# A change to a kernel

A Trainium2 kernel in raw Bass. Each change is traced through the code before it is run; then its result is given, and at the end why.

## The inputs

From the reference program:

~~~python
kernel_name = 'mk_gnn_resnorm_d2_gnn_r8_5ea9e6'
~~~

The reference program's inputs, by name, type and shape:

~~~text
x: float32 [12500, 64]
src: int32 [400000]
dst: int32 [400000]
L0_gnn_W: float32 [64, 128]
L0_gnn_b: float32 [64]
L0_gnn_gamma: float32 [64]
L0_gnn_beta: float32 [64]
L1_gnn_Ws1: float32 [64, 64]
L1_gnn_Wd1: float32 [64, 64]
L1_gnn_as1: float32 [2, 32]
L1_gnn_ad1: float32 [2, 32]
L1_gnn_b1: float32 [64]
L1_gnn_Ws2: float32 [64, 64]
L1_gnn_Wd2: float32 [64, 64]
L1_gnn_as2: float32 [2, 32]
L1_gnn_ad2: float32 [2, 32]
L1_gnn_b2: float32 [64]
L1_gnn_Ws3: float32 [64, 64]
L1_gnn_Wd3: float32 [64, 64]
L1_gnn_as3: float32 [2, 32]
L1_gnn_ad3: float32 [2, 32]
L1_gnn_b3: float32 [64]
~~~

## The kernel

This version passes the check below. Parts that the changes do not touch are left out, as marked.

~~~python
from contextlib import ExitStack
import numpy as np
import concourse.bass as bass
from concourse import mybir
P = 128
N, E, C, H, CH = 12500, 400000, 64, 2, 32
EPP = E // P
J = 25
SLOTS = 5
ITER = EPP // (J * SLOTS)
JI = J * SLOTS
CHUNKS = EPP // J
NPP = 98
NPAD = NPP * P
LASTN = N - (P - 1) * NPP
GN = 7
GROUPS = NPP // GN
PAIRS = GROUPS // 2
ROW = C + 4
SW = H * (CH + 1)
J1 = J + 1
QB, QS = 11, 3
QN = QB * QS
BL = 125
BPP = EPP // BL
LAYERS = 3
BIG = 3.0e38
TINY = 1.0e-30
BN_EPS, LN_EPS = 1e-5, 1e-5
SLOPE0, SLOPE1 = 0.3, 0.2
ONE_STEP = J * 16
def build(nc, x, src, dst, W0, b0, gamma, beta, Ws, Wd, a_s, a_d, bias, out):
    f32, i32, bf16 = mybir.dt.float32, mybir.dt.int32, mybir.dt.bfloat16
    ALU, ACT, AX = mybir.AluOpType, mybir.ActivationFunctionType, mybir.AxisListType.X
    ctx = ExitStack()
    with ctx:
        def sb(name, shape, dt=f32):
            return ctx.enter_context(nc.sbuf_tensor(name, shape, dt))
        def ps(name, shape):
            return ctx.enter_context(nc.psum_tensor(name, shape, f32))
        def sem(name):
            return ctx.enter_context(nc.semaphore(name))
        def dram(name, shape, dt=f32):
            return nc.dram_tensor(name, shape, dt, kind="Internal").ap()
# ... lines 45 to 49 left out
        msgs = dram("msgs", (CHUNKS, P, C * J))
        src_ids = sb("src_ids", [P, EPP + JI], i32)
        keep = sb("keep", [P, EPP])
        reset = sb("reset", [P, EPP])
        feats_pad = sb("feats_pad", [P, (NPP + GN) * C])
        rows = sb("rows", [P, SLOTS * J * ROW])
        ring_ids = sb("ring_ids", [P, JI], i32)
        X = sb("X", [P, SW * J1])
        F = sb("F", [P, SW * J1])
        S = sb("S", [P, SW * J1])
# ... lines 60 to 66 left out
        exps = sb("exps", [P, 2, H, J])
        alpha_raw = sb("alpha_raw", [P, JI, 2])
        alpha_e = sb("alpha_e", [P, H, JI + 1])
        node_rows = sb("node_rows", [P, 2, GN * ROW])
        feats = feats_pad[:, 0:NPP * C].rearrange("p (n c) -> p n c", c=C)
# ... lines 72 to 116 left out
        before = sb("before", [P, 1])
        hist = sb("hist", [P, NPP + 1])
        query = sb("query", [P, NPP + 1 + QN])
        count = sb("count", [P, NPP + 1])
        qi = sb("qi", [P, NPP + 1 + QN], i32)
        blk = sb("blk", [P, NPP + 1 + QN])
        cnt = sb("cnt", [P, QB])
        blk_i = sb("blk_i", [P, QN], i32)
        step_i = sb("step_i", [P, P], i32)
        owner, within = sb("owner", [P, BPP]), sb("within", [P, BPP])
# ... lines 127 to 133 left out
        pexp = sb("pexp", [P, 2, SW])
        dst_i = rows[:, 0:EPP].bitcast(i32)
        D = rows[:, EPP:2 * EPP]
        got = [rows[:, a:a + QB * BL].bitcast(i32).rearrange("p (q k) -> p q k", k=BL)
               for a in (0, QB * BL, 2 * EPP)]
        got_f = X[:, 0:QB * BL].rearrange("p (q k) -> p q k", k=BL)
        cmp_b = ein[:, 0:QB * BL].rearrange("p (q k) -> p q k", k=BL)
        hot_p = F[:, :].bitcast(bf16)[:, 0:BPP * P].rearrange("p (t q) -> p t q", q=P)
        hot_i = S[:, :].bitcast(bf16)[:, 0:BPP * NPP].rearrange("p (t i) -> p t i", i=NPP)
        wide = ein[:, :], X[:, :]
        slot_rows = rows[:, :].rearrange("p (s j r) -> p s j r", s=SLOTS, r=ROW)
        CW = SW * J1
        X2, F2, S2 = (rows[:, n * CW:(n + 1) * CW] for n in range(3))
        stage2 = rows[:, 3 * CW:3 * CW + J * ROW].rearrange("p (j r) -> p j r", r=ROW)
        in2 = rows[:, 3 * CW + J * ROW:3 * CW + J * ROW + C * J]
        conv_in, conv_u = (ein[:, :], in2), (z[:, :], z2[:, :])
        conv_x, conv_f, conv_s = (X[:, :], X2), (F[:, :], F2), (S[:, :], S2)
        conv_st = (stage_rows[:, :, :], stage2)
        X4 = X[:, :].rearrange("p (h c j) -> p h c j", h=H, j=J1)
        F4 = F[:, :].rearrange("p (h c j) -> p h c j", h=H, j=J1)
        S3 = S[:, :].rearrange("p (c j) -> p c j", j=J1)
        X3 = X[:, :].rearrange("p (c j) -> p c j", j=J1)
        F3 = F[:, :].rearrange("p (c j) -> p c j", j=J1)
        z3 = z[:, :].rearrange("p (c j) -> p c j", j=J)
        z23 = z2[:, :].rearrange("p (c j) -> p c j", j=J)
        ein_jc = ein[:, :].rearrange("p (j c) -> p j c", c=C)
        node4 = [node_rows[:, k, :].rearrange("p (n r) -> p n r", r=ROW) for k in range(2)]
        tst = [tstage[:, k, :].rearrange("p (n r) -> p n r", r=ROW) for k in range(2)]
        ast = [astage[:, k, :].rearrange("p (n r) -> p n r", r=C) for k in range(2)]
        pT = ps("pT", [P, 2, 512])
        pP = ps("pP", [P, 3, 512])
        conv_p6 = pP[:, 0:2, 0:3 * (ROW + C)].rearrange("p m (n r) -> p m n r", n=3)
        pR = ps("pR", [P, 512])
        pB = ps("pB", [P, 512])
        pS = ps("pS", [P, 512])
        in_dst, in_prev, in_src, in_x, in_w0, in_w = (
            sem(n) for n in ("in_dst", "in_prev", "in_src", "in_x", "in_w0", "in_w"))
        zero_filled = sem("zero_filled")
        searched = [sem(f"searched{k}") for k in range(QS)]
        table_written = [sem(f"table_written{k}") for k in range(2)]
        starts_scattered = [sem(f"starts_scattered{k}") for k in range(2)]
        firsts_gathered, firsts_written = sem("firsts_gathered"), sem("firsts_written")
        conv_gathered = [sem(f"conv_gathered{k}") for k in range(SLOTS)]
        gat_gathered = [sem(f"gat_gathered{k}") for k in range(SLOTS)]
        ein_loaded, msgs_stored = sem("ein_loaded"), sem("msgs_stored")
        sums_stored = [sem(f"sums_stored{k}") for k in range(2)]
        msgs_loaded = [sem(f"msgs_loaded{k}") for k in range(2)]
        terms_loaded = [sem(f"terms_loaded{k}") for k in range(2)]
        terms_scattered = [sem(f"terms_scattered{k}") for k in range(2)]
        alpha_loaded = sem("alpha_loaded")
        nodes_fetched = [sem(f"nodes_fetched{k}") for k in range(2)]
        patch_gathered, patch_scattered = sem("patch_gathered"), sem("patch_scattered")
        out_stored = sem("out_stored")
        zeros_ready, consts_ready, clears_done, conv_ready = (
            sem(n) for n in ("zeros_ready", "consts_ready", "clears_done", "conv_ready"))
        w0_T, w0_ready, wcat_ready = sem("w0_T"), sem("w0_ready"), sem("wcat_ready")
        hot_ready, hist_ready, totals_ready, before_ready = (
            sem(n) for n in ("hot_ready", "hist_ready", "totals_ready", "before_ready"))
        search_ready, ids_ready = sem("search_ready"), sem("ids_ready")
        flag_ready, flag_T = sem("flag_ready"), sem("flag_T")
        pool_turn = sem("pool_turn")
        sp_turn, act_turn, pe_turn, dve_turn = (sem(n) for n in ("sp_turn", "act_turn", "pe_turn", "dve_turn"))
        h_ready, h_T, hT_ready, projected, staged = (
            sem(n) for n in ("h_ready", "h_T", "hT_ready", "projected", "staged"))
        stage_free = [sem(f"stage_free{k}") for k in range(2)]
        slot_ready = sem("slot_ready")
        ein_free, X_ready, X_free, z_ready, z_free = (
            sem(n) for n in ("ein_free", "X_ready", "X_free", "z_ready", "z_free"))
        stat_ready, stat_summed = sem("stat_ready"), sem("stat_summed")
        var_ready, dev_ready = sem("var_ready"), sem("dev_ready")
        bn_ready, bn_done, shifted, conv_u_free, conv_F, conv_sum, starts_ready, search_done = (
            sem(n) for n in ("bn_ready", "bn_done", "shifted", "conv_u_free", "conv_F", "conv_sum", "starts_ready",
                            "search_done"))
        rows_staged, sums_free = sem("rows_staged"), sem("sums_free")
# ... lines 208 to 215 left out
        PARTS = ((0, 112), (112, P - 1))
        table_p = table.rearrange("(p i) r -> p i r", i=NPP)
        dterm_p = dst_term.rearrange("(p i) r -> p i r", i=NPP)
        sums_p = sums.rearrange("(p j) r -> p j r", j=EPP)
        convd_p = conv_dst[0:E, :].rearrange("(p j) r -> p (j r)", j=EPP)
        gatd_p = gat_dst[0:E, :].rearrange("(p j) r -> p j r", j=EPP)
        dst_p = dst.rearrange("(p j) -> p j", j=EPP)
        dst_blocks = dst.rearrange("(b k) -> b k", k=BL)
        block = ctx.enter_context(nc.Block())
        @block.sync
        def _(sp):
            def held(s, v):
                sp.wait_ge(s, v)
                sp.sem_inc(sp_turn, 1)
            sp.dma_start(dst_i, dst_p).then_inc(in_dst, 16)
            sp.wait_ge(clears_done, 1)
            with nc.allow_non_contiguous_dma(reason="one id per partition"):
                sp.dma_start(prev_i[1:P, :], dst_p[0:P - 1, EPP - 1:EPP]).then_inc(in_prev, 16)
            for lo, hi in PARTS:
                sp.dma_start(feats[lo:hi, :, :], x_p[lo:hi, :, :]).then_inc(in_x, 16)
            sp.dma_start(feats[P - 1:P, 0:LASTN, :], x[(P - 1) * NPP:N, :].rearrange("(a i) c -> a i c", a=1)).then_inc(in_x, 16)
            sp.dma_start(w0[:, :], W0).then_inc(in_w0, 16)
            for t, v in ((b0b, b0), (gammab, gamma), (betab, beta)):
                sp.dma_start(t[:, :], v.partition_broadcast(P)).then_inc(in_w0, 16)
            sp.dma_start(src_ids[:, 0:EPP], src.rearrange("(p j) -> p j", j=EPP)).then_inc(in_src, 16)
            sp.dma_start(src_ids[:, EPP:EPP + JI], src.rearrange("(p j) -> p j", j=EPP)[:, 0:JI]).then_inc(in_src, 16)
            for l in range(LAYERS):
                sp.dma_start(ws[:, l, :], Ws[l]).then_inc(in_w, 16)
                sp.dma_start(wd[:, l, :], Wd[l]).then_inc(in_w, 16)
                sp.dma_start(asb[:, l, :], a_s[l].rearrange("h c -> (h c)").partition_broadcast(C)).then_inc(in_w, 16)
                sp.dma_start(adb[:, l, :], a_d[l].rearrange("h c -> (h c)").partition_broadcast(C)).then_inc(in_w, 16)
                sp.dma_start(biasb[:, l, :], bias[l].partition_broadcast(P)).then_inc(in_w, 16)
            for k in range(2):
                sp.sem_inc(stage_free[k], 1)
            sp.sem_inc(z_free, 1)
            sp.sem_inc(sums_free, 2)
            sp.sem_inc(alpha_free, 1)
            def write_table(stage, h0):
                with sp.Fori(0, PAIRS) as it:
                    for k in range(2):
                        held(staged, 2 * (h0 + it) + k + 2)
                        sp.dma_start(table_p[:, bass.ds((2 * it + k) * GN, GN), :], tst[k]).then_inc(table_written[k], 16)
                        if stage == 0:
                            sp.dma_start(dterm_p[:, bass.ds((2 * it + k) * GN, GN), :], ast[k]).then_inc(table_written[k], 16)
                    for k in range(2):
                        done = h0 + it + 1
                        held(table_written[k], 32 * (it + 1) if stage == 0 else 16 * (done + PAIRS))
                        if stage > 0:
                            held(starts_scattered[k], 16 * GN * (done - PAIRS))
                        sp.sem_inc(stage_free[k], 1)
            write_table(0, 0)
            def load_terms(it, k):
                sp.dma_start(ast[k], dterm_p[:, bass.ds((2 * it + k) * GN, GN), :]).then_inc(terms_loaded[k], 16)
            for k in range(2):
                load_terms(0, k)
            with sp.Fori(1, PAIRS) as it:
                for k in range(2):
                    held(terms_scattered[k], 16 * GN * it)
                    load_terms(it, k)
            sp.wait_ge(firsts_gathered, 16)
            for k in range(2):
                sp.wait_ge(terms_scattered[k], 16 * GN * PAIRS)
            sp.dma_start(convd_p[:, 0:C], first_rows[:, 0:C]).then_inc(firsts_written, 16)
            sp.wait_ge(firsts_written, 16)
            with sp.Fori(0, CHUNKS) as c:
                held(ein_free, c + 1)
                sp.dma_start(ein[:, :], convd_p[:, bass.ds(c * (J * C), J * C)]).then_inc(ein_loaded, 16)
                held(z_ready, c + 1)
                sp.dma_start(msgs[bass.ds(c, 1), :, :].rearrange("a p n -> (a p) n"), z[:, :]).then_inc(msgs_stored, 16)
                held(msgs_stored, 16 * (c + 1))
                sp.sem_inc(z_free, 1)
            def load_msgs(c, k):
                sp.dma_start(conv_in[k], msgs[bass.ds(c, 1), :, :].rearrange("a p n -> (a p) n")).then_inc(msgs_loaded[k], 16)
            def store_sums(K, row0, k):
                held(rows_staged, K + 3)
                sp.dma_start(sums_p[:, bass.ds(row0, J), :], conv_st[k]).then_inc(sums_stored[k], 16)
            def sums_are_stored(k, uses):
                held(sums_stored[k], 16 * uses)
                sp.sem_inc(sums_free, 1)
            def conv_step(c, k, more):
                if more:
                    held(shifted, c + 1)
                    load_msgs(c + 2, k)
                store_sums(c, c * J, k)
            load_msgs(0, 0)
            sp.wait_ge(conv_ready, 1)
            load_msgs(1, 1)
            conv_step(0, 0, True)
            with sp.Fori(0, CHUNKS // 2 - 1) as it:
                conv_step(2 * it + 1, 1, True)
                sums_are_stored(0, it + 1)
# ... lines 307 to 313 left out
            def gat_layer(L):
                write_table(1, (L + 1) * PAIRS)
                held(firsts_gathered, 16 * (L + 2))
                with nc.allow_non_contiguous_dma(reason="two values per partition"):
                    sp.dma_start(gatd_p[:, 0:1, :].rearrange("p a r -> p (a r)"), first_rows[:, C + 2:ROW]).then_inc(firsts_written, 16)
                held(firsts_written, 16 * (L + 2))
                with sp.Fori(0, ITER) as it:
                    held(alpha_free, L * ITER + it + 1)
                    sp.dma_start(alpha_raw[:, :, :], gatd_p[:, bass.ds(it * JI, JI), :]).then_inc(alpha_loaded, 16)
                    for b in range(SLOTS):
                        K = (L + 1) * CHUNKS + it * SLOTS + b
                        store_sums(K, it * JI + b * J, 0)
                        sums_are_stored(0, K + 1 - CHUNKS // 2)
            with sp.Fori(0, LAYERS) as L:
                gat_layer(L)
            half = NPP // 2
            for n, (a, b) in enumerate(((0, half), (half, NPP))):
                sp.wait_ge(out_ready, (n + 1) * GROUPS // 2)
                for lo, hi in PARTS:
                    sp.dma_start(out_p[lo:hi, a:b, :], feats[lo:hi, a:b, :]).then_inc(out_stored, 16)
                e = min(b, LASTN)
                sp.dma_start(out[(P - 1) * NPP + a:(P - 1) * NPP + e, :].rearrange("(a i) c -> a i c", a=1),
                             feats[P - 1:P, a:e, :]).then_inc(out_stored, 16)
            sp.wait_ge(out_stored, 96)
        @block.gpsimd
        def _(pool):
            def at(col):
                return bass.IndirectOffsetOnAxis(ap=col, axis=0)
            def gather(out_, table_, col):
                return pool.indirect_dma_start(out=out_, out_offset=None, in_=table_, in_offset=at(col))
            def scatter(table_, col, in_):
                return pool.indirect_dma_start(out=table_, out_offset=at(col), in_=in_, in_offset=None)
            pool.memset(ident[:, :], 0.0)
            pool.iota(qi[:, :], pattern=[[1, NPP + 1 + QN]], base=-1, channel_multiplier=NPP)
            pool.memset(tri[:, :], 1.0)
            pool.iota(step_i[:, :], pattern=[[NPP, P]], base=0, channel_multiplier=0)
            pool.iota(edge0[:, :], pattern=[[1, 1]], base=0, channel_multiplier=EPP)
            pool.drain()
            pool.affine_select(out=ident[:, :], in_=ident[:, :], compare_op=ALU.not_equal, fill=1.0, base=0,
                               pattern=[[-1, P]], channel_multiplier=1)
            pool.affine_select(out=tri[:, :], in_=tri[:, :], compare_op=ALU.is_gt, fill=0.0, base=0,
                               pattern=[[1, P]], channel_multiplier=-1).then_inc(consts_ready, 1)
            def zero_fill(n):
                pool.dma_start(convd_p[:, bass.ds(n * (JI * C), JI * C)].rearrange("p (a n) -> p a n", a=SLOTS),
                               z[:, None, :].to_broadcast([P, SLOTS, J * C])).then_inc(zero_filled, 16)
            FILLS = 3
            pool.wait_ge(zeros_ready, 1)
            with pool.Fori(0, (NPP + 1) // QN) as it:
                for k in range(QS):
                    pool.wait_ge(search_ready, it * QS + k + 1)
                    pool.sem_inc(pool_turn, 1)
                    for q in range(QB):
                        gather(got[k][:, q, :], dst_blocks, blk_i[:, k * QB + q:k * QB + q + 1]).then_inc(searched[k], 16)
                    zero_fill(it * FILLS + k)
            pool.dma_start(gatd_p[:, :, :].rearrange("p (a j) r -> p a (j r)", a=5),
                           z[:, None, 0:EPP * 2 // 5].to_broadcast([P, 5, EPP * 2 // 5])).then_inc(zero_filled, 16)
            def scatter_starts(k, target, values, scattered):
                for n in range(GN):
                    scatter(target, start_ring[:, k, n:n + 1], values[:, n, :]).then_inc(scattered[k], 16)
            def table_done(uses):
                for k in range(2):
                    pool.wait_ge(stage_free[k], uses + 1)
                pool.sem_inc(pool_turn, 1)
            def gather_firsts(source, width):
                gather(first_rows[:, 0:width], source, first_ids[:, 0:1]).then_inc(firsts_gathered, 16)
            def edge_turn(gathered, K0, it, fills=()):
                for b in range(SLOTS):
                    pool.wait_ge(slot_ready, K0 + it * SLOTS + b + 1)
                    pool.sem_inc(pool_turn, 1)
                    for j in range(J):
                        gather(slot_rows[:, b, j, :], table, ring_ids[:, b * J + j:b * J + j + 1])\
                            .then_inc(gathered[b], 16)
                    for n in fills[b::SLOTS]:
                        zero_fill(n)
            def complete_first_rows(t):
                pool.wait_ge(sums_free, (t + 1) * CHUNKS + 2)
                pool.sem_inc(pool_turn, 1)
                gather(patch[:, :], sums, patch_ids[:, 0:1]).then_inc(patch_gathered, 16)
                pool.wait_ge(patch_ready, t + 1)
                pool.sem_inc(pool_turn, 1)
                scatter(sums, patch_ids[:, 0:1], patch[:, :]).then_inc(patch_scattered, 16)
                pool.wait_ge(patch_scattered, 16 * (t + 1))
                pool.sem_inc(pool_turn, 1)
            def fetch_nodes(t, it, k):
                pool.wait_ge(node_ids, t * (GROUPS + 2) + 2 * it + k + 1)
                pool.sem_inc(pool_turn, 1)
                for n in range(GN):
                    gather(node4[k][:, n, :], sums, end_ring[:, k, n:n + 1]).then_inc(nodes_fetched[k], 16)
            table_done(PAIRS)
            pool.wait_ge(search_done, 1)
            gather_firsts(dst_term, C)
            edge_turn(conv_gathered, 0, 0, range(FILLS * ((NPP + 1) // QN), ITER))
            pool.wait_ge(zero_filled, 16 * (ITER + 1))
            with pool.Fori(0, PAIRS) as it:
                for k in range(2):
                    pool.wait_ge(terms_loaded[k], 16 * (it + 1))
                    pool.sem_inc(pool_turn, 1)
                    pool.wait_ge(starts_ready, 2 * it + k + 1)
                    pool.sem_inc(pool_turn, 1)
                    scatter_starts(k, conv_dst, ast[k], terms_scattered)
            with pool.Fori(1, ITER) as it:
                edge_turn(conv_gathered, 0, it)
            def shift(c, k, n):
                pool.wait_ge(msgs_loaded[k], 16 * (n + 1))
                pool.sem_inc(pool_turn, 1)
                pool.wait_ge(conv_u_free, c + 1)
                pool.tensor_tensor(conv_u[k].rearrange("p (c j) -> p c j", j=J),
                                   conv_in[k].rearrange("p (c j) -> p c j", j=J),
                                   bn_t[:, :, None].to_broadcast([P, C, J]), ALU.add).then_inc(shifted, 1)
            pool.wait_ge(conv_ready, 1)
            with pool.Fori(0, CHUNKS // 2) as it:
                for k in range(2):
                    shift(2 * it + k, k, it)
            shift(CHUNKS - 1, 0, CHUNKS // 2)
            with pool.Fori(0, LAYERS) as L:
                complete_first_rows(L)
                def scatter_alphas(it, k):
                    pool.wait_ge(staged, (L + 1) * GROUPS + 2 * it + k + 2)
                    pool.sem_inc(pool_turn, 1)
                    scatter_starts(k, gat_dst, tst[k][:, :, C + 2:ROW], starts_scattered)
                for k in range(2):
                    fetch_nodes(L, 0, k)
                with pool.Fori(0, PAIRS - 1) as it:
                    for k in range(2):
                        fetch_nodes(L, it + 1, k)
                        scatter_alphas(it, k)
                for k in range(2):
                    scatter_alphas(PAIRS - 1, k)
                table_done((L + 2) * PAIRS)
                gather_firsts(table, ROW)
                with pool.Fori(0, ITER) as it:
                    edge_turn(gat_gathered, (L + 1) * CHUNKS, it)
            complete_first_rows(LAYERS)
            with pool.Fori(0, PAIRS) as it:
                for k in range(2):
                    fetch_nodes(LAYERS, it, k)
        @block.scalar
        def _(act):
            def held(s, v):
                act.wait_ge(s, v)
                act.sem_inc(act_turn, 1)
# ... lines 455 to 457 left out
            act.wait_ge(in_x, 48)
            def project(stage, h0):
                with act.Fori(0, PAIRS) as it:
                    for k in range(2):
                        q = 2 * (h0 + it) + k
                        if stage == 1:
                            deviation(2 * it + k)
                        act.wait_ge(h_T, q + 2)
                        nc.scalar.copy(hT[:, 0:4 * P], pT[0:C, 0, 0:4 * P])
                        nc.scalar.copy(hT[:, 4 * P:GN * P], pT[0:C, 1, 0:3 * P]).then_inc(hT_ready, 1)
                        if stage == 0:
                            nc.scalar.copy(hg[:, :, :], feats_pad[:, bass.ds((q + 1) * GN * C, GN * C)]
                                           .rearrange("p (n c) -> p n c", c=C)).then_inc(h_ready, 1)
                        act.wait_ge(projected, q + 1)
                        act.sem_inc(act_turn, 1)
                        held(stage_free[k], h0 + it + 1)
                        if stage > 0:
                            nc.scalar.copy(start_ring[:, k, :], start_ids[:, bass.ds((2 * it + k) * GN, GN)])
                        else:
                            for out_, a, b in ((tst[k], 0, ROW), (ast[k], ROW, ROW + C)):
# ... lines 478 to 482 left out
            def deviation(i):
                act.wait_ge(var_ready, i + 1)
                nc.scalar.activation(var[:, :], var[:, :], ACT.Sqrt).then_inc(dev_ready, 1)
            def tails(t):
                act.wait_ge(tail_in, 2 * t + 1)
                nc.scalar.activation(tail_row[:, :, :], tail_row[:, :, :], ACT.Exp).then_inc(tail_exp, 1)
                act.wait_ge(tail_in, 2 * t + 2)
                nc.scalar.activation(pexp[:, :, :], pexp[:, :, :], ACT.Exp).then_inc(tail_exp, 1)
# ... lines 491 to 493 left out
            for k in range(2):
                nc.scalar.copy(start_ring[:, k, :], start_ids[:, k * GN:(k + 1) * GN]).then_inc(starts_ready, 1)
            with act.Fori(1, PAIRS) as it:
                for k in range(2):
                    held(terms_scattered[k], 16 * GN * it)
                    nc.scalar.copy(start_ring[:, k, :], start_ids[:, bass.ds((2 * it + k) * GN, GN)]).then_inc(starts_ready, 1)
            with act.Fori(0, CHUNKS) as c:
                act.wait_ge(ein_loaded, 16 * (c + 1))
                act.sem_inc(act_turn, 1)
                held(X_free, c + 1)
                nc.scalar.copy(F3[:, 0:C, 1:J1], keep[:, None, bass.ds(c * J, J)].to_broadcast([P, C, J]))
                nc.scalar.copy(X3[:, 0:C, 1:J1], ein_jc.rearrange("p j c -> p c j")).then_inc(X_ready, 1)
                act.drain().then_inc(ein_free, 1)
            act.wait_ge(bn_ready, 1)
            nc.scalar.activation(part[:, 0, :], part[:, 0, :], ACT.Sqrt).then_inc(dev_ready, 1)
            def decay(c, k):
                held(conv_sum, c + 1)
                nc.scalar.copy(conv_f[k].rearrange("p (c j) -> p c j", j=J1)[:, :, 1:J1],
                               keep[:, None, bass.ds(c * J, J)].to_broadcast([P, SW, J])).then_inc(conv_F, 1)
            def stage_sums(c, k):
                act.wait_ge(conv_sum, c + 3)
                act.sem_inc(act_turn, 1)
                act.wait_ge(sums_free, c + 1)
                nc.scalar.copy(conv_st[k][:, :, 0:SW],
                               conv_s[k].rearrange("p (c j) -> p j c", j=J1)[:, 1:J1, :]).then_inc(rows_staged, 1)
            act.wait_ge(conv_ready, 1)
            decay(0, 0)
            with act.Fori(0, CHUNKS // 2) as it:
                for k in range(2):
                    decay(2 * it + k + 1, 1 - k)
                    stage_sums(2 * it + k, k)
            stage_sums(CHUNKS - 1, 0)
            def gat_pass(L):
                with act.Fori(0, ITER) as it:
                    for b in range(SLOTS):
                        K = L * CHUNKS + it * SLOTS + b
                        act.wait_ge(exps_in, K + 1)
                        for h in range(H):
                            nc.scalar.activation(F4[:, h, :, 1:J1],
                                                 exps[:, 0, h, None, :].to_broadcast([P, CH + 1, J]), ACT.Exp)
                        nc.scalar.activation(X4[:, :, CH, 1:J1], exps[:, 1, :, :], ACT.Exp).then_inc(weights_ready, 1)
                        act.wait_ge(gat_sum, K + 1)
# ... lines 536 to 539 left out
            tails(0)
            project(1, PAIRS)
            gat_pass(0)
            with act.Fori(1, LAYERS) as L:
                tails(L)
                project(2, (L + 1) * PAIRS)
                gat_pass(L)
            tails(LAYERS)
            with act.Fori(0, GROUPS) as g:
                deviation(GROUPS + g)
        @block.tensor
        def _(pe):
# ... lines 552 to 565 left out
            nc.tensor.transpose(pR[0:SW, 0:P], ends[:, 0, :], ident[:, :]).then_inc(flag_T, 1)
            def project(stage, h0):
                with pe.Fori(0, PAIRS) as it:
                    for k in range(2):
                        q = 2 * (h0 + it) + k
                        pe.wait_ge(h_ready, q + 1 + (stage > 0))
                        pe.sem_inc(pe_turn, 1)
                        for n in range(GN):
# ... lines 574 to 578 left out
                        for n in range(GN):
                            lhsT = hT[:, n * P:(n + 1) * P]
                            if stage == 0:
                                o = (n % 3) * (ROW + C)
                                last = nc.tensor.matmul(pP[:, n // 3, o:o + ROW + C], lhsT, rhs0[:, :], start=True, stop=True)
# ... lines 584 to 586 left out
            def tails(t):
                pe.wait_ge(ends_ready, t + 1)
                pe.sem_inc(pe_turn, 1)
                for k in range(2):
                    last = nc.tensor.transpose(pR[0:SW, k * P:(k + 1) * P], ends[:, k, :], ident[:, :])
                last.then_inc(ends_T, 1)
                pe.wait_ge(carry_ready, t + 1)
                pe.sem_inc(pe_turn, 1)
                nc.tensor.transpose(pB[:, 0:SW], sum_row[:, 0:P], ident[0:SW, 0:SW])
                nc.tensor.transpose(pB[:, P:P + SW], max_row[:, 0:P], ident[0:SW, 0:SW]).then_inc(carry_T, 1)
            project(0, 0)
            pe.wait_ge(stat_ready, 1)
            nc.tensor.matmul(pS[:, 0:2 * C], ones[:, :], stat[:, :, :].rearrange("p a c -> p (a c)"),
                             start=True, stop=True).then_inc(stat_summed, 1)
            with pe.Fori(0, LAYERS) as L:
                tails(L)
                project(1, (L + 1) * PAIRS)
            tails(LAYERS)
        @block.vector
        def _(dve):
            v = nc.vector
            def bc(ap, shape):
                return ap.to_broadcast(shape)
            v.memset(z[:, :], 0.0).then_inc(zeros_ready, 1)
            v.memset(prev_i[:, :], -1)
            v.memset(feats[96:P, LASTN:NPP, :], 0.0)
# ... lines 613 to 622 left out
            dve.drain()
            firsts = D[:, 0:EPP:BL]
            for lo, hi in ((0, BPP // 2), (BPP // 2, BPP)):
                n = hi - lo
                w = wide[lo > 0][:, 0:n * P].rearrange("p (t q) -> p t q", q=P)
                v.tensor_tensor(w, firsts[:, lo:hi, None].to_broadcast([P, n, P]),
                                steps[:, None, :].to_broadcast([P, n, P]), ALU.is_ge)
                dve.drain()
                v.tensor_reduce(owner[:, lo:hi], w, AX, ALU.add)
# ... lines 632 to 634 left out
            v.tensor_tensor(within[:, :], firsts, owner[:, :], ALU.subtract)
            v.tensor_tensor(hot_p, owner[:, :, None].to_broadcast([P, BPP, P]),
                            steps[:, None, :].to_broadcast([P, BPP, P]), ALU.is_equal)
            dve.drain()
            v.tensor_scalar(places[:, :], query[:, 1:NPP + 1], query[:, 1:2], None, ALU.subtract)
            dve.drain()
            v.tensor_tensor(hot_i, within[:, :, None].to_broadcast([P, BPP, NPP]),
                            places[:, None, :].to_broadcast([P, BPP, NPP]), ALU.is_equal).then_inc(hot_ready, 1)
            dve.wait_ge(in_w0, 64)
            v.tensor_scalar(sign[:, :], gammab[:, :], 0.0, None, ALU.is_ge)
# ... lines 645 to 666 left out
            for k in range(QS):
                v.tensor_copy(blk_i[:, k * QB:(k + 1) * QB], blk[:, k * QB:(k + 1) * QB]).then_inc(search_ready, 1)
            v.tensor_tensor(keep[:, 1:EPP], D[:, 1:EPP], D[:, 0:EPP - 1], ALU.is_equal)
            v.memset(keep[:, 0:1], 0.0)
            v.tensor_scalar(reset[:, :], D, D[:, 0:1], None, ALU.is_equal)
            v.tensor_tensor(flags[:, 1:2], D[:, 0:1], D[:, EPP - 1:EPP], ALU.is_equal)
            dve.wait_ge(in_prev, 16)
            v.tensor_copy(flags[:, 4:5], prev_i[:, :])
# ... lines 675 to 687 left out
            dve.wait_ge(in_src, 32)
            v.tensor_copy(ring_ids[:, :], src_ids[:, 0:JI]).then_inc(slot_ready, SLOTS)
            v.tensor_copy(ends[:, 0, :], bc(flags[:, 3:4], [P, SW])).then_inc(flag_ready, 1)
            with dve.Fori(0, (NPP + 1) // QN) as it:
                for k in range(QS):
                    my = slice(k * QB, (k + 1) * QB)
                    dve.wait_ge(searched[k], 16 * QB * (it + 1))
                    v.tensor_copy(got_f, got[k])
                    dve.drain()
                    v.tensor_tensor(cmp_b, query[:, bass.ds(it * QN + k * QB, QB)][:, :, None].to_broadcast([P, QB, BL]),
                                    got_f, ALU.is_ge)
                    v.tensor_copy(blk_i[:, my], blk[:, bass.ds((it + 1) * QN + k * QB, QB)]).then_inc(search_ready, 1)
                    dve.drain()
                    v.tensor_reduce(cnt[:, :], cmp_b, AX, ALU.add)
                    dve.drain()
                    v.scalar_tensor_tensor(count[:, bass.ds(it * QN + k * QB, QB)], blk[:, bass.ds(it * QN + k * QB, QB)],
                                           float(BL), cnt[:, :], ALU.mult, ALU.add)
                    dve.drain()
# ... lines 706 to 733 left out
            dve.drain().then_inc(X_free, 1)
            with dve.Fori(0, ITER) as it:
                for b in range(SLOTS):
                    c = it * SLOTS + b
                    dve.wait_ge(X_ready, c + 1)
                    v.tensor_copy(X3[:, 0:C, 0:1], S3[:, 0:C, J:J1])
# ... lines 740 to 742 left out
                    dve.drain()
                    dve.wait_ge(conv_gathered[b], ONE_STEP * (it + 1))
                    dve.sem_inc(dve_turn, 1)
                    dve.wait_ge(z_free, c + 1)
                    v.tensor_tensor(z3, S3[:, 0:C, 1:J1], slot_rows[:, b, :, 0:C].rearrange("p j c -> p c j"),
                                    ALU.add).then_inc(z_ready, 1)
                    dve.drain()
                    v.tensor_copy(ring_ids[:, b * J:(b + 1) * J], src_ids[:, bass.ds((it + 1) * JI + b * J, J)])\
                        .then_inc(slot_ready, 1)
                    v.tensor_tensor(z2[:, :], z[:, :], z[:, :], ALU.mult)
# ... lines 753 to 791 left out
            def conv_step(c, k):
# ... lines 793 to 807 left out
                dve.drain()
            with dve.Fori(0, CHUNKS // 2) as it:
                for k in range(2):
                    conv_step(2 * it + k, k)
# ... lines 812 to 814 left out
            def complete_first_rows(t):
                last_row = stage_rows[:, J - 1, :]
                v.tensor_copy(ends[:, 0, :], last_row[:, 0:SW])
                for h in range(H):
                    last = v.tensor_copy(ends[:, 1, h * (CH + 1):(h + 1) * (CH + 1)],
                                         bc(last_row[:, SW + h:SW + h + 1], [P, CH + 1]))
                last.then_inc(ends_ready, 1)
                dve.wait_ge(ends_T, t + 1)
                v.tensor_tensor_scan(max_row[:, 1:P + 1], reset_row[:, :], pR[0:SW, P:2 * P], 0.0, ALU.add, ALU.max)
                dve.drain()
                v.tensor_tensor(tail_row[:, 0, :], max_row[:, 0:P], reset_row[:, :], ALU.add)
                v.tensor_tensor(tail_row[:, 1, :], pR[0:SW, P:2 * P], max_row[:, 1:P + 1], ALU.subtract)
                dve.drain()
                v.tensor_tensor(tail_row[:, 0, :], tail_row[:, 0, :], max_row[:, 1:P + 1], ALU.subtract).then_inc(tail_in, 1)
                dve.wait_ge(tail_exp, 2 * t + 1)
                v.tensor_tensor(tail_row[:, 1, :], tail_row[:, 1, :], pR[0:SW, 0:P], ALU.mult)
                dve.drain()
                v.tensor_tensor_scan(sum_row[:, 1:P + 1], tail_row[:, 0, :], tail_row[:, 1, :], 0.0, ALU.mult, ALU.add)\
                    .then_inc(carry_ready, 1)
                dve.wait_ge(patch_gathered, 16 * (t + 1))
                for h in range(H):
                    v.tensor_copy(pmax[:, 0, h * (CH + 1):(h + 1) * (CH + 1)],
                                  bc(patch[:, SW + h:SW + h + 1], [P, CH + 1]))
                dve.wait_ge(carry_T, t + 1)
                v.tensor_scalar(pmax[:, 1, :], pB[:, P:P + SW], flags[:, 0:1], None, ALU.add)
                dve.drain()
                v.tensor_tensor(pmax[:, 2, :], pmax[:, 0, :], pmax[:, 1, :], ALU.max)
                dve.drain()
                v.tensor_tensor(pexp[:, 0, :], pmax[:, 0, :], pmax[:, 2, :], ALU.subtract)
                v.tensor_tensor(pexp[:, 1, :], pmax[:, 1, :], pmax[:, 2, :], ALU.subtract).then_inc(tail_in, 1)
                dve.wait_ge(tail_exp, 2 * t + 2)
                v.tensor_tensor(pexp[:, 0, :], pexp[:, 0, :], patch[:, 0:SW], ALU.mult)
                v.tensor_tensor(pexp[:, 1, :], pexp[:, 1, :], pB[:, 0:SW], ALU.mult)
                dve.drain()
                v.tensor_tensor(patch[:, 0:SW], pexp[:, 0, :], pexp[:, 1, :], ALU.add).then_inc(patch_ready, 1)
            def put_ids(g, k):
                v.tensor_copy(end_ring[:, k, :], end_ids[:, bass.ds(g * GN, GN)]).then_inc(node_ids, 1)
            def node_means(t, it, k, q):
                g = 2 * it + k
                dve.drain()
                dve.wait_ge(nodes_fetched[k], 16 * GN * (t * PAIRS + it + 1))
                r = node4[k][:, :, 0:SW].rearrange("p n (h c) -> p n h c", h=H)
                v.reciprocal(rden[:, :, :], r[:, :, :, CH])
                dve.drain()
                v.tensor_tensor(rden[:, :, :], rden[:, :, :],
                                has[:, bass.ds(g * GN, GN)][:, :, None].to_broadcast([P, GN, H]), ALU.mult)
                dve.drain()
                if q is not None:
                    dve.wait_ge(h_T, q + 1)
                    dve.sem_inc(dve_turn, 1)
                v.tensor_tensor(hg2[:, :, :].rearrange("p n (h c) -> p n h c", h=H), r[:, :, :, 0:CH],
                                rden[:, :, :, None].to_broadcast([P, GN, H, CH]), ALU.mult)
                dve.drain()
                put_ids(g + 2, k)
            def layer_norm(g, i, target):
                mine = feats[:, bass.ds(g * GN, GN), :]
                v.tensor_tensor(hg2[:, :, :], hg2[:, :, :], mine, ALU.add)
                dve.drain()
# ... lines 873 to 875 left out
                dve.drain()
                v.tensor_tensor(hg2[:, :, :], hg2[:, :, :], mean[:, :, None].to_broadcast([P, GN, C]), ALU.subtract)
                dve.drain()
                v.tensor_tensor(sq[:, :, :], hg2[:, :, :], hg2[:, :, :], ALU.mult)
# ... lines 880 to 886 left out
                return v.tensor_tensor(target if target is not None else mine, hg2[:, :, :],
                                       var[:, :, None].to_broadcast([P, GN, C]), ALU.mult)
            def gat_pass(L):
                with dve.Fori(0, ITER) as it:
                    dve.drain()
                    dve.wait_ge(alpha_loaded, 16 * (L * ITER + it + 1))
                    v.tensor_copy(alpha_e[:, :, 0:1], alpha_e[:, :, JI:JI + 1])
                    dve.drain()
                    for h in range(H):
                        last = v.tensor_tensor_scan(alpha_e[:, h, 1:JI + 1], keep[:, bass.ds(it * JI, JI)],
                                                    alpha_raw[:, :, h], alpha_e[:, h, 0:1], ALU.mult, ALU.add)
                    last.then_inc(alpha_free, 1)
                    dve.drain()
                    for b in range(SLOTS):
                        K = L * CHUNKS + it * SLOTS + b
                        dve.wait_ge(gat_gathered[b], ONE_STEP * (L * ITER + it + 1))
                        v.tensor_tensor(logit0[:, :, :], slot_rows[:, b, :, C:C + 2].rearrange("p j h -> p h j"),
                                        alpha_e[:, :, 1 + b * J:1 + (b + 1) * J], ALU.add)
# ... lines 905 to 910 left out
                        dve.drain()
                        mask = reset[:, bass.ds(it * JI + b * J, J)]
                        for h in range(H):
                            v.tensor_tensor_scan(run_max[:, h, 1:J1], mask, logit[:, h, :], run_max[:, h, 0:1],
                                                 ALU.add, ALU.max)
                        dve.drain()
                        v.tensor_tensor(exps[:, 0, :, :], run_max[:, :, 0:J],
                                        mask[:, None, :].to_broadcast([P, H, J]), ALU.add)
                        v.tensor_tensor(exps[:, 1, :, :], logit[:, :, :], run_max[:, :, 1:J1], ALU.subtract)
                        dve.drain()
# ... lines 921 to 923 left out
                        v.tensor_tensor(X4[:, :, 0:CH, 1:J1],
                                        slot_rows[:, b, :, 0:C].rearrange("p j (h c) -> p h c j", h=H),
                                        X4[:, :, CH:CH + 1, 1:J1].to_broadcast([P, H, CH, J]), ALU.mult)
                        dve.drain()
                        v.tensor_tensor_scan(S[:, :], F[:, :], X[:, :], 0.0, ALU.mult, ALU.add).then_inc(gat_sum, 1)
                        v.tensor_copy(ring_ids[:, b * J:(b + 1) * J], src_ids[:, bass.ds((it + 1) * JI + b * J, J)])\
                            .then_inc(slot_ready, 1)
                dve.drain()
                dve.wait_ge(rows_staged, (L + 2) * CHUNKS + 2)
                dve.sem_inc(dve_turn, 1)
            def node_groups(t, finish):
                dve.drain()
                for k in range(2):
                    put_ids(k, k)
                with dve.Fori(0, PAIRS) as it:
                    for k in range(2):
                        finish(it, k)
            def after_conv(it, k):
                q = GROUPS + 2 * it + k
                node_means(0, it, k, q)
                v.tensor_tensor(hg2[:, :, :], hg2[:, :, :], bn_s[:, None, :].to_broadcast([P, GN, C]), ALU.mult)
                dve.drain()
                layer_norm(2 * it + k, 2 * it + k, hg[:, :, :])
                dve.drain()
                v.tensor_copy(feats[:, bass.ds((2 * it + k) * GN, GN), :], hg[:, :, :]).then_inc(h_ready, 1)
            complete_first_rows(0)
            v.tensor_copy(wl[:, :], wcat[:, 0, :])
# ... lines 951 to 957 left out
                def after_gat(it, k):
                    q = (L + 1) * GROUPS + 2 * it + k
                    node_means(L, it, k, q)
                    v.tensor_tensor(hg2[:, :, :], hg2[:, :, :], bias_l[:, None, :].to_broadcast([P, GN, C]), ALU.add)
                    dve.drain()
                    v.tensor_scalar(hg[:, :, :], hg2[:, :, :], 0.0, None, ALU.max).then_inc(h_ready, 1)
# ... lines 964 to 966 left out
            def after_last(it, k):
                node_means(LAYERS, it, k, None)
                v.tensor_tensor(hg2[:, :, :], hg2[:, :, :], biasb[:, LAYERS - 1, None, :].to_broadcast([P, GN, C]), ALU.add)
                dve.drain()
                layer_norm(2 * it + k, GROUPS + 2 * it + k, None).then_inc(out_ready, 1)
            node_groups(LAYERS, after_last)
_WEIGHTS = ["L1_gnn_Ws", "L1_gnn_Wd", "L1_gnn_as", "L1_gnn_ad", "L1_gnn_b"]
def kernel(**inputs):
# ... lines 975 to 978 left out
    def given(name):
        a = np.ascontiguousarray(inputs[name])
        arrays[name] = a
        return nc.dram_tensor(name, a.shape, mybir.dt.from_np(a.dtype), kind="ExternalInput").ap()
    first = [given(n) for n in ("x", "src", "dst", "L0_gnn_W", "L0_gnn_b", "L0_gnn_gamma", "L0_gnn_beta")]
    layers = [[given(f"{n}{l + 1}") for l in range(LAYERS)] for n in _WEIGHTS]
    out = nc.dram_tensor("out", (N, C), mybir.dt.float32, kind="ExternalOutput").ap()
# ... lines 986 to 988 left out
~~~

## The check

Each version is built for the chip and then run in the instruction-level simulator with its race detector on. The run must end, and the outputs must be finite and agree with the reference within bounds. A version can fail by a data race, a semaphore race, a deadlock, NaN or inf, wrong values, a read of memory that it has not written, or a refusal by the build. The simulator fills memory that was never written with NaN and refuses most reads of bytes that still belong to an earlier tile.

## Change 1, to the kernel above

~~~diff
--- before.py
+++ after.py
@@ -168,7 +168,8 @@
         pS = ps("pS", [P, 512])
         in_dst, in_prev, in_src, in_x, in_w0, in_w = (
             sem(n) for n in ("in_dst", "in_prev", "in_src", "in_x", "in_w0", "in_w"))
-        zero_filled = sem("zero_filled")
+        zero_filled = [sem(f"zero_filled{k}") for k in range(2)]
+        gat_zeroed = sem("gat_zeroed")
         searched = [sem(f"searched{k}") for k in range(QS)]
         table_written = [sem(f"table_written{k}") for k in range(2)]
         starts_scattered = [sem(f"starts_scattered{k}") for k in range(2)]
@@ -250,6 +251,15 @@
             sp.sem_inc(z_free, 1)
             sp.sem_inc(sums_free, 2)
             sp.sem_inc(alpha_free, 1)
+            EARLY, PER_PAIR = 2, 2
+            def zero_fill(n, k):
+                sp.dma_start(convd_p[:, bass.ds(n * (JI * C), JI * C)].rearrange("p (a n) -> p a n", a=SLOTS),
+                             z[:, None, :].to_broadcast([P, SLOTS, J * C])).then_inc(zero_filled[k], 16)
+            sp.wait_ge(zeros_ready, 1)
+            sp.dma_start(gatd_p[:, :, :].rearrange("p (a j) r -> p a (j r)", a=5),
+                         z[:, None, 0:EPP * 2 // 5].to_broadcast([P, 5, EPP * 2 // 5])).then_inc(gat_zeroed, 16)
+            for n in range(EARLY):
+                zero_fill(n, n % 2)
             def write_table(stage, h0):
                 with sp.Fori(0, PAIRS) as it:
                     for k in range(2):
@@ -257,6 +267,9 @@
                         sp.dma_start(table_p[:, bass.ds((2 * it + k) * GN, GN), :], tst[k]).then_inc(table_written[k], 16)
                         if stage == 0:
                             sp.dma_start(dterm_p[:, bass.ds((2 * it + k) * GN, GN), :], ast[k]).then_inc(table_written[k], 16)
+                    if stage == 0:
+                        for n in range(PER_PAIR):
+                            zero_fill(it * PER_PAIR + EARLY + n, n % 2)
                     for k in range(2):
                         done = h0 + it + 1
                         held(table_written[k], 32 * (it + 1) if stage == 0 else 16 * (done + PAIRS))
@@ -264,6 +277,12 @@
                             held(starts_scattered[k], 16 * GN * (done - PAIRS))
                         sp.sem_inc(stage_free[k], 1)
             write_table(0, 0)
+            FILLED = EARLY + PER_PAIR * PAIRS
+            with sp.Fori(0, (ITER - FILLED) // 2) as it:
+                for k in range(2):
+                    held(zero_filled[k], 16 * (it + FILLED // 2))
+                    zero_fill(2 * it + FILLED + k, k)
+            zero_fill(ITER - 1, 0)
             def load_terms(it, k):
                 sp.dma_start(ast[k], dterm_p[:, bass.ds((2 * it + k) * GN, GN), :]).then_inc(terms_loaded[k], 16)
             for k in range(2):
@@ -353,20 +372,12 @@
                                pattern=[[-1, P]], channel_multiplier=1)
             pool.affine_select(out=tri[:, :], in_=tri[:, :], compare_op=ALU.is_gt, fill=0.0, base=0,
                                pattern=[[1, P]], channel_multiplier=-1).then_inc(consts_ready, 1)
-            def zero_fill(n):
-                pool.dma_start(convd_p[:, bass.ds(n * (JI * C), JI * C)].rearrange("p (a n) -> p a n", a=SLOTS),
-                               z[:, None, :].to_broadcast([P, SLOTS, J * C])).then_inc(zero_filled, 16)
-            FILLS = 3
-            pool.wait_ge(zeros_ready, 1)
             with pool.Fori(0, (NPP + 1) // QN) as it:
                 for k in range(QS):
                     pool.wait_ge(search_ready, it * QS + k + 1)
                     pool.sem_inc(pool_turn, 1)
                     for q in range(QB):
                         gather(got[k][:, q, :], dst_blocks, blk_i[:, k * QB + q:k * QB + q + 1]).then_inc(searched[k], 16)
-                    zero_fill(it * FILLS + k)
-            pool.dma_start(gatd_p[:, :, :].rearrange("p (a j) r -> p a (j r)", a=5),
-                           z[:, None, 0:EPP * 2 // 5].to_broadcast([P, 5, EPP * 2 // 5])).then_inc(zero_filled, 16)
             def scatter_starts(k, target, values, scattered):
                 for n in range(GN):
                     scatter(target, start_ring[:, k, n:n + 1], values[:, n, :]).then_inc(scattered[k], 16)
@@ -376,15 +387,13 @@
                 pool.sem_inc(pool_turn, 1)
             def gather_firsts(source, width):
                 gather(first_rows[:, 0:width], source, first_ids[:, 0:1]).then_inc(firsts_gathered, 16)
-            def edge_turn(gathered, K0, it, fills=()):
+            def edge_turn(gathered, K0, it):
                 for b in range(SLOTS):
                     pool.wait_ge(slot_ready, K0 + it * SLOTS + b + 1)
                     pool.sem_inc(pool_turn, 1)
                     for j in range(J):
                         gather(slot_rows[:, b, j, :], table, ring_ids[:, b * J + j:b * J + j + 1])\
                             .then_inc(gathered[b], 16)
-                    for n in fills[b::SLOTS]:
-                        zero_fill(n)
             def complete_first_rows(t):
                 pool.wait_ge(sums_free, (t + 1) * CHUNKS + 2)
                 pool.sem_inc(pool_turn, 1)
@@ -402,8 +411,11 @@
             table_done(PAIRS)
             pool.wait_ge(search_done, 1)
             gather_firsts(dst_term, C)
-            edge_turn(conv_gathered, 0, 0, range(FILLS * ((NPP + 1) // QN), ITER))
-            pool.wait_ge(zero_filled, 16 * (ITER + 1))
+            edge_turn(conv_gathered, 0, 0)
+            pool.wait_ge(zero_filled[0], 16 * (ITER // 2 + 1))
+            pool.wait_ge(zero_filled[1], 16 * (ITER // 2))
+            pool.wait_ge(gat_zeroed, 16)
+            pool.sem_inc(pool_turn, 1)
             with pool.Fori(0, PAIRS) as it:
                 for k in range(2):
                     pool.wait_ge(terms_loaded[k], 16 * (it + 1))
~~~

### Trace

1. The hunks, in order.
 - Semaphores: `zero_filled` becomes two semaphores, and `gat_zeroed` is new.
 - SP, before the table: new `zero_fill(n, k)` on `convd_p` from `z`, a wait on `zeros_ready`, the `gatd_p` fill, and two early fills.
 - SP, `write_table`: two fills per pair when `stage == 0`.
 - SP, after `write_table(0, 0)`: a loop of `(ITER - FILLED) // 2` trips and a last fill.
 - Pool: its `zero_fill`, its `zeros_ready` wait, the fills in the search loop and the `gatd_p` fill are removed.
 - Pool, `edge_turn`: the `fills` parameter goes.
 - Pool, before the term scatters: three waits and a `pool_turn` increment replace one wait.

2. Constants. `EPP` = 400000/128 = 3125, `JI` = 125, `ITER` = 25, `CHUNKS` = 125, `GROUPS` = 14, `PAIRS` = 7. `FILLED` = 2 + 2·7 = 16.

3. Is every slice of `convd_p` filled? The early fills are n = 0, 1. In `write_table`, `it * PER_PAIR + EARLY + n` gives 2, 3 at it = 0, then 8, 9 at it = 3, and 14, 15 at it = 6. The later loop has 9 // 2 = 4 trips: 16, 17 at it = 0, 20, 21 at it = 2, and 22, 23 at it = 3. `zero_fill(ITER - 1, 0)` gives 24. All of 0 to 24 occur once. The last ends at 24·8000 + 8000 = 200000, which is `EPP * C`, so nothing is missed or out of bounds. `stage` is a Python integer, so the fills are not emitted for the later calls with stage 1.

4. Semaphore totals. `n % 2` sends n = 0 to parity 0. In `write_table` the argument is the inner `n % 2`, and the slice number 2·it + 2 + n has the same parity. After 16 fills each semaphore stands at 8·16 = 128 when all have landed. The loop adds four to each, making 12. The last adds one to semaphore 0, so the totals are 13·16 = 208 and 12·16 = 192. Pool waits for `16 * (ITER // 2 + 1)` = 208 and `16 * (ITER // 2)` = 192. Both waits equal the totals, so neither can pass early and neither is unreachable.

5. Can a wait on SP be met by a mix of increments? The Trainium skill's DMA page warns that two DMAs in flight on one semaphore can fill a partial count. At it = 0, `held(zero_filled[k], 16 * (it + FILLED // 2))` asks for 128, and exactly eight DMAs with that k have been issued. At it = 2 it asks for 160 with ten issued, and at it = 3 for 176 with eleven. Each wait is for everything issued so far, so no later DMA can stand in for an earlier one. Fill 22 and fill 24 are both in flight on semaphore 0, but no wait asks for 192 there; the only later one is Pool's 208. The up to eight fills in flight before the loop likewise have no partial wait. `gat_zeroed` has a single DMA and is waited on at 16. Nothing ambiguous remains.

6. Are the reads of `z` ordered after its memset? `v.memset(z[:, :], 0.0).then_inc(zeros_ready, 1)` is the first Vector instruction shown, and `sp.wait_ge(zeros_ready, 1)` precedes all fills in program order on SP. The earlier SP wait on `clears_done` does not depend on any fill in the lines shown. This side is closed.

7. Is `z` overwritten while a fill still reads it? `sp.sem_inc(z_free, 1)` now comes just before the fills, so `dve.wait_ge(z_free, c + 1)` at c = 0 gives no protection. The other route has to hold. The Vector write at c = 0 sits behind `dve.wait_ge(X_ready, c + 1)`. `X_ready` comes from ScalarE after `ein_loaded`. The `ein` load is issued by SP after `sp.wait_ge(terms_scattered[k], 16 * GN * PAIRS)`. Those scatters are issued by Pool only after its waits for 208, 192 and `gat_zeroed` ≥ 16. A full count means every fill landed, and so was read. The chain is complete, the last fill of n = 24 included. Vector lines 706 to 733 are left out; Pool's old fills in the first `edge_turn` were subject to the same lines, and the diff changes none of them.

8. DRAM ordering on `conv_dst`. The term scatters come after Pool's waits. The write `sp.dma_start(convd_p[:, 0:C], ...)` and the `ein` loads come after `terms_scattered`, so they follow the fills transitively. SP's queue order is not relied on, which matters because the DMA page gives none for completion. `gather_firsts(dst_term, C)` and the `table` gathers touch other tensors.

9. DRAM ordering on `gat_dst`. The first scatter, `scatter_starts(k, gat_dst, ...)`, is in the layer loop, after `pool.wait_ge(gat_zeroed, 16)` in Pool's program. SP's write of the first values and the `alpha_raw` loads follow Pool's scatters through `starts_scattered` in `write_table(1, ...)`. Closed by the new wait.

10. Legality of the moved DMAs on SP. The operands are `z` in SBUF, partitions in dim 0, step 0 in the middle of the source, and a DRAM destination with contiguous rows. A repeated source is allowed by the DMA page. The fill shape is [128, 5, 1600] on both sides; the `gatd_p` shape is [128, 5, 1250], and 1250 fits in `z`'s 1600 columns. No accumulation is asked, and `z` is float32 by default, as `dram` tensors are unless given a dtype; the declarations of `conv_dst`, `gat_dst` and `z` are in left-out lines, though `z` is stored to the float32 `msgs` from SP. With 128 partitions k = 16, so each engine gets 8·5 = 40 rows, far below 65,535. `bass.ds` with an expression of the loop register is already the form of SP's own transfers.

11. Does removing Pool's block drop an ordering? Pool's `zeros_ready` wait covered only the first Vector instruction, and Pool no longer reads `z`. The search gathers write `got[k]` behind `search_ready`, which Vector increments after `v.tensor_copy(got_f, got[k])` and a drain. `conv_gathered[b]` increments are untouched. The `edge_turn` calls in the loops pass no `fills`, so the new signature fits. All old uses of the single `zero_filled` visible are gone.

12. Can a cycle form? The waits that the change adds on SP for the fills are only on `zeros_ready` and on the fills' own completions. Pool at the new waits has already issued its search and first edge gathers, and needs only SP's progress. SP reaches fill 24 after `write_table(0, 0)`, which needs `staged` from ScalarE and `stage_free` from SP. SP next issues `load_terms(0, k)` without waiting for Pool; its first `terms_scattered` wait is later. There is no cycle.

13. Weighing. The riskiest access is SP's DMA read of `z` after `z_free` was already given. It closes through `pool.wait_ge(zero_filled[0], 16 * (ITER // 2 + 1))` and its companions, then `terms_scattered`, `ein_loaded` and `X_ready`. Coverage, totals and partial waits agree with the numbers. The remaining doubt is in the left-out lines and in the builder's handling of the moved broadcasts. The forecast is a pass.

Verdict before the run: it passes the check (chance of passing: 91 in 100).

### Result

The version passed the check.

## Why change 1 passed

A near version failed with a semaphore race:

~~~text
SemaphoreRace: SP (I-161) waits for semaphore $106 zero_filled >= 256, which can be met by SP (I-133) (incremented it to 256) and also by SP (I-166) (incremented it to 288): on hardware the wait may pass after either.
~~~

From that version to this one (the hunks that bear on the fault; one other is left out):

~~~diff
--- before.py
+++ after.py
@@ -169,5 +169,6 @@
         in_dst, in_prev, in_src, in_x, in_w0, in_w = (
             sem(n) for n in ("in_dst", "in_prev", "in_src", "in_x", "in_w0", "in_w"))
-        zero_filled = sem("zero_filled")
+        zero_filled = [sem(f"zero_filled{k}") for k in range(2)]
+        gat_zeroed = sem("gat_zeroed")
         searched = [sem(f"searched{k}") for k in range(QS)]
         table_written = [sem(f"table_written{k}") for k in range(2)]
@@ -252,12 +253,12 @@
             sp.sem_inc(alpha_free, 1)
             EARLY, PER_PAIR = 2, 2
-            def zero_fill(n):
+            def zero_fill(n, k):
                 sp.dma_start(convd_p[:, bass.ds(n * (JI * C), JI * C)].rearrange("p (a n) -> p a n", a=SLOTS),
-                             z[:, None, :].to_broadcast([P, SLOTS, J * C])).then_inc(zero_filled, 16)
+                             z[:, None, :].to_broadcast([P, SLOTS, J * C])).then_inc(zero_filled[k], 16)
             sp.wait_ge(zeros_ready, 1)
             sp.dma_start(gatd_p[:, :, :].rearrange("p (a j) r -> p a (j r)", a=5),
-                         z[:, None, 0:EPP * 2 // 5].to_broadcast([P, 5, EPP * 2 // 5])).then_inc(zero_filled, 16)
+                         z[:, None, 0:EPP * 2 // 5].to_broadcast([P, 5, EPP * 2 // 5])).then_inc(gat_zeroed, 16)
             for n in range(EARLY):
-                zero_fill(n)
+                zero_fill(n, n % 2)
             def write_table(stage, h0):
                 with sp.Fori(0, PAIRS) as it:
@@ -269,5 +270,5 @@
                     if stage == 0:
                         for n in range(PER_PAIR):
-                            zero_fill(it * PER_PAIR + EARLY + n)
+                            zero_fill(it * PER_PAIR + EARLY + n, n % 2)
                     for k in range(2):
                         done = h0 + it + 1
@@ -277,7 +278,10 @@
                         sp.sem_inc(stage_free[k], 1)
             write_table(0, 0)
-            with sp.Fori(EARLY + PER_PAIR * PAIRS, ITER) as n:
-                held(zero_filled, 16 * (n - 1))
-                zero_fill(n)
+            FILLED = EARLY + PER_PAIR * PAIRS
+            with sp.Fori(0, (ITER - FILLED) // 2) as it:
+                for k in range(2):
+                    held(zero_filled[k], 16 * (it + FILLED // 2))
+                    zero_fill(2 * it + FILLED + k, k)
+            zero_fill(ITER - 1, 0)
             def load_terms(it, k):
                 sp.dma_start(ast[k], dterm_p[:, bass.ds((2 * it + k) * GN, GN), :]).then_inc(terms_loaded[k], 16)
~~~

The place most exposed is SP's own throttle loop. Before it, eight fills per semaphore have been issued: slices 0 to 15, split by parity. `held(zero_filled[k], 16 * (it + FILLED // 2))` then asks for 128, 144, 160 and 176. At each point exactly 8, 9, 10 and 11 fills with that `k` have been issued, so the value needs all of them and no later fill can supply it. Pool's waits ask for 208 and 192, the full totals of 13 and 12 fills, and `gat_zeroed` has one DMA.

The near version put 26 DMAs on one semaphore and waited with `held(zero_filled, 16 * (n - 1))`. At n = 17 that is 256, while 18 DMAs (288) have been issued. The message says just this: `>= 256` can be met by the increment to 256 and by the one to 288. The message supplies the rule, and the DMA page agrees: engines finish independently, so a partial count of DMAs in flight does not show which have landed.

`z` stays zero until all fills have read it, because Vector's first shown write to `z` after the memset, the add into `z3`, needs `X_ready`, which follows `ein_loaded`, `terms_scattered` and Pool's full waits.

The trace in hindsight. The forecast was right. Step 5 decided it: it compares each `held` value with the number of fills issued on that semaphore, 128 for eight, 160 for ten, 176 for eleven. Step 4's totals recount to 208 and 192, and step 3's slices to 0 through 24, once each. Steps 7 and 10 touched left-out lines (706 to 733, and the declarations of `z`, `conv_dst` and `gat_dst`). The pass settles for the simulator that those lines raise no race on `z` and that the build accepts the moved broadcasts. Behaviour on a chip is not run.

To carry over. When DMAs kept in flight are throttled by a semaphore, compare each wait value with 16 times the DMAs already issued on it. If more have been issued than the wait asks for, and the increment of an extra one is not ordered after the increments the wait counts, split the stream over semaphores so that every wait asks for its full count.
